# A change to a kernel

A Trainium2 kernel in raw Bass. Each change is traced through the code before it is run; then its result is given, and at the end why.

## The inputs

The reference program's inputs, by name, type and shape:

~~~text
L0_attn_hidden_states: float32 [8, 256, 256]
L0_attn_Wq: float32 [2048, 256]
L0_attn_Wk: float32 [8192, 256]
L0_attn_Wv: float32 [8192, 256]
L0_attn_conv_q: float32 [2048, 4]
L0_attn_conv_k: float32 [8192, 4]
L0_attn_conv_v: float32 [8192, 4]
L0_attn_Wf1: float32 [128, 256]
L0_attn_Wf2: float32 [2048, 128]
L0_attn_Wb: float32 [64, 256]
L0_attn_A_log: float32 [16]
L0_attn_dt_bias: float32 [2048]
L0_attn_Wg1: float32 [128, 256]
L0_attn_bg1: float32 [128]
L0_attn_Wg2: float32 [2048, 128]
L0_attn_bg2: float32 [2048]
L0_attn_onorm_w: float32 [128]
L0_attn_Wo: float32 [256, 2048]
L0_ffn_SU_ug: float32 [256]
L0_ffn_SU_dp: float32 [1024]
L0_ffn_Wscale_ug: float32 [2048]
L0_ffn_Wscale_dp: float32 [256]
L0_ffn_W_up: float32 [1024, 256]
L0_ffn_W_gate: float32 [1024, 256]
L0_ffn_W_down: float32 [256, 1024]
~~~

## The kernel

This version passes the check below. Parts that the changes do not touch are left out, as marked.

~~~python
from contextlib import ExitStack
import numpy as np
import concourse.bass as bass
from concourse import mybir
F32 = mybir.dt.float32
U32 = mybir.dt.uint32
ALU = mybir.AluOpType
ACT = mybir.ActivationFunctionType
P = 128
T = 256
D = 256
R = 4
INTER = 1024
SCALE = 128.0 ** -0.5
LN_SHIFT = 20
NBLK = 9
MUL, ADD, SUB, MAX = ALU.mult, ALU.add, ALU.subtract, ALU.max
C_ID, C_ONE, C_MEAN, C_RESET, C_BD, C_MD = 0, 128, 256, 384, 896, 928
# ... lines 19 to 22 left out
def constants():
# ... lines 24 to 33 left out
    ts, m = r % 8, (r % 32) // 8
# ... lines 35 to 48 left out
class Queue:
    def __init__(self, sem, serial=False):
        self.sem, self.n, self.items, self.last, self.seen = sem, 0, [], None, {}
        self.serial = serial
    def do(self, f):
        if self.serial and self.last is not None:
            self.wait(self.tok())
        self.last = [f, None]
        self.items.append(self.last)
    def tok(self):
        if self.last[1] is None:
            self.n += 1
            self.last[1] = (self.sem, 1, self.n)
        return self.last[1][0], self.last[1][2]
    def wait(self, *toks):
        for t in toks:
            if t is not None and self.seen.get(t[0].name, 0) < t[1]:
                self.seen[t[0].name] = t[1]
                self.items.append((t[0], t[1]))
    def flush(self):
        self.wait(self.tok())
# ... lines 70 to 77 left out
class Channel:
    def __init__(self, sem):
        self.sem, self.n = sem, 0
    def start(self, q, out, in_):
        self.n += 16
# ... lines 83 to 103 stand in the diff
    ctx = ExitStack()
    with ctx:
        def sem(name):
            return ctx.enter_context(nc.semaphore(name))
        pe, ac, dv, po, sp = (Queue(sem(f"s_{n}"), n in ("ac", "dv", "po")) for n in ("pe", "ac", "dv", "po", "sp"))
        chans = {}
        def dma(name, o, i):
            if name not in chans:
                chans[name] = Channel(sem(f"d_{name}"))
            return chans[name].start(sp, o, i)
# ... lines 114 to 124 left out
        bank = [ctx.enter_context(nc.psum_tensor(f"bank{i}", [P, 512], F32)) for i in range(8)]
        cs = ctx.enter_context(nc.sbuf_tensor("cs", [P, C_HAD], F32))
        ident = cs[:, C_ID:C_ID + P]
        ones = cs[:, C_ONE:C_ONE + P]
# ... lines 129 to 131 left out
        one_c = cs[:, C_SMALL + 2:C_SMALL + 3]
        def mm(o, l, r, start=True, stop=True):
            pe.do(lambda e: e.matmul(o, l, r, start=start, stop=stop, skip_group_check=True))
        def tr(o, i):
            pe.do(lambda e: e.transpose(o, i, ident))
        def act(o, i, f, bias=0.0, scale=1.0):
            if f == ACT.Copy:
                ac.do(lambda e: e.activation(o, i, f, scale=scale))
            else:
                ac.do(lambda e: e.activation(o, i, f, bias=bias, scale=scale))
        def tt(q, o, a, b, op):
            q.do(lambda e: e.tensor_tensor(o, a, b, op))
        def ts(q, o, a, s1, s2, op0, op1):
            if op1 is None:
                q.do(lambda e: e.tensor_scalar(o, a, s1, None, op0))
            else:
                q.do(lambda e: e.tensor_scalar(o, a, s1, s2, op0, op1))
        def stt(o, a, s, b, op0, op1):
            dv.do(lambda e: e.scalar_tensor_tensor(out=o, in0=a, scalar=s, in1=b, op0=op0, op1=op1))
# ... lines 151 to 169 left out
        def ffn(src, first):
            tctx = ExitStack()
            def sb(name, shape):
                return tctx.enter_context(nc.sbuf_tensor(f"{name}{int(first)}", shape, F32))
# ... lines 174 to 177 left out
            xn = sb("xn", [P, 4, D])
            xT = sb("xT", [P, 2, 512])
            x1 = sb("x1", [P, 2, 4, D])
# ... lines 181 to 207 left out
            if first:
                hd = sb("hd", [P, 2, P])
                had, nhad = hd[:, 0, :], hd[:, 1, :]
                pe.wait(t_wu, t_wd, dma("hd", hd[:, :, :], cst[:, C_HAD:C_END].rearrange("p (a c) -> p a c", a=2)))
# ... lines 212 to 231 left out
                sp.wait(t_wuh, t_wdh)
# ... lines 233 to 239 left out
                fg = sb("fg", [P, 2, 2, 512])
# ... lines 241 to 279 left out
            for n in range(NT):
                pr = n % 2
                if n + 1 < NT:
                    if n >= 1:
                        sp.wait(xfree)
# ... lines 285 to 314 left out
                sp.wait(xfree)
                dst = (x1_d if first else out).rearrange("(n j p) d -> n p j d", j=4, p=P)
# ... lines 317 to 343 left out
                sp.wait(ac.tok())
                dma(f"p{pr}", xnT_d[n], xT2[:, pr])
                dma(f"p{pr}", fg_d[n], fg[:, pr])
                x2tok[pr] = dma(f"p{pr}", beta_d.rearrange("(n j p) r -> n p j r", j=4, p=P)[n], bt[:, pr])
            barrier()
            for b in bfree:
                b.clear()
            tctx.close()
        def delta():
# ... lines 353 to 359 stand in the diff
            dtb = vc[:, H * 36:H * 37]
            bg2 = vc[:, H * 37:H * 38]
            alog = vc[:, H * 38:H * 39]
            onw = vc[:, H * 39:H * 39 + 1]
            posA = sb("posA", [P, H])
            negA = sb("negA", [P, H])
# ... lines 366 to 383 stand in the diff
            kexp = sb("kexp", [P, 2, 16, P])
            kdT = sb("kdT", [P, 2, 16, P])
            qn = sb("qn", [P, 2, 512])
            At = sb("At", [P, 2, 16, 32])
# ... lines 388 to 394 stand in the diff
            LZp = sb("LZp", [64, 32, 32])
            LT = sb("LT", [64, 256])
            Ztf = sb("Ztf", [P, 16, P])
            Zc = sb("Zc", [P, 16, 64])
            Ys = sb("Ys", [P, 8, 32])
            Y4 = sb("Y4", [P, 8, 64])
# ... lines 401 to 407 stand in the diff
            ac.wait(t_vc)
            act(posA[:, :], alog, ACT.Exp)
            dv.wait(t_vc, ac.tok())
            po.wait(ac.tok())
            ts(dv, negA[:, :], posA[:, :], -1.0, None, MUL, None)
            t_nega = dv.tok()
            zero(dv, Pd[:, :, :, :, :])
            zero(dv, Zc[:, :, :])
            zero(dv, Ztf[:, :, :])
            zero(po, LZ[:, :, :])
            t_zero = dv.tok()
            ac.wait(t_nega)
            sp.wait(t_zero)
# ... lines 421 to 440 stand in the diff
                tk["WO", s] = dma(f"WO{s % 2}", WO[:, s % 2, :], wo[h])
            def load_x(n):
                sp.wait(fr["xn"])
                dma("xn", xnT[:, :, :], xnT_d[n])
# ... lines 445 to 678 stand in the diff
                    s34 = bank[3][:, 0:480].rearrange("p (n c) -> p n c", n=4)
                    pd = Pd[:, b % 2]
                    dv.wait(t, fr["Pd"][b % 2])
                    def put(o, m, cols, d, c):
                        mk = cs[:, m:m + cols].bitcast(U32).rearrange("p (n c) -> p n c", c=c)
                        dv.do(lambda e: e.copy_predicated(o, mk, d.rearrange("p n (a c) -> p n a c", c=c)))
                    rows = pd.rearrange("p n i t -> p (n i) t")
                    dv.do(lambda e: e.copy_predicated(pd.rearrange("p n i t -> p n (i t)"),
                                                      cs[:, C_MD:C_M0].bitcast(U32).rearrange("p (n c) -> p n c", n=4),
                                                      src[:, :, 0:40]))
                    put(rows[:, :, 1:8:2], C_M0, 80, src[:, :, 40:60], 4)
                    put(pd.rearrange("p n i (a c b) -> p (n i a) c b", a=2, c=2)[:, :, 1, :], C_M1, 80,
# ... lines 691 to 697 stand in the diff
                       bd.unsqueeze(1).broadcast_to([P, 4, 4, 8]), MUL)
                    t_at = dv.tok()
                    ac.wait(t, t_pd)
                    ac.wait(fr["Pk"])
                    act(Pk[:, n, :].rearrange("p n (t i) -> p n i t", i=R), pd[:, :, 0:R, :], ACT.Copy)
                    fr["Pd"][b % 2] = ac.tok()
                    tk["Pk", s] = ac.tok()
                    for p in range(2):
                        q = slice(64 * p, 64 * p + 32)
                        act(E3[q, pr, n, :], s34[q, :, 0:32], ACT.Copy)
                    s4 = s34[0:64, :, 40:120].rearrange("p n (g c) -> p n g c", g=2)
                    act(E4[:, pr, n, :, :], s4[:, :, :, 0:32], ACT.Copy)
                    ac.wait(t_at)
                    for p in range(2):
                        q = slice(64 * p, 64 * p + 32)
                        act(At[q, pr, n, 16 * p + 8:16 * p + 16], s34[q, :, 32:40], ACT.Copy)
# ... lines 714 to 733 stand in the diff
                    sp.wait(tk["Pk", s])
                    fr["Pk"] = t = dma(f"m{pr}", m_d[pr].rearrange("n g r c -> (g r) n c"), Pk[:, :, :])
                    sp.wait(t, fr["LA"])
                    for i in range(R):
                        dma("la", LA[:, :, :].rearrange("l (t i) c -> l t i c", i=R)[:, :, i, :],
                            m_d[pr].rearrange("n g (i t) c -> (n g) i t c", i=R)[:, i])
                    bv = beta_d.rearrange("(m l t) (h i) -> m l t h i", l=64, t=8, i=R)
                    tk["LA", s] = dma("la", LB[:, :].rearrange("l (t i) -> l t i", i=R), bv[n, :, :, h, :])
                def solve():
                    po.wait(tk["LA", s], fr["LZ"])
# ... lines 744 to 757 left out
                    cp(po, LZp[:, :, :].rearrange("l r (i t) -> l r i t", i=R), zv)
                    po.flush()
                    cp(po, LA[:, :, :].rearrange("l c (i t) -> l c i t", i=R),
                       LZ[:, :, :].rearrange("l (t i) c -> l c i t", i=R))
                    tk["LZ", s] = po.tok()
                def back():
                    sp.wait(tk["LZ", s])
                    for q in range(2):
                        t = dma(f"z{pr}", z_d[pr, q].rearrange("n g r c -> (n g) r c"), (LZp, LA)[q][:, :, :])
                    fr["LZ"] = fr["LA"] = t
                    sp.wait(t, fr["Ztf"])
                    def rows(q, g, i):
                        return z_d[pr, q, :, g].rearrange("n (t i) c -> i t n c", i=R)[i]
                    for i in range(R):
                        for g in range(4):
                            k = slice(32 * g + 8 * i, 32 * g + 8 * i + 8)
                            tk["Ztf", s] = dma("zt", Ztf[k, :, 32 * g:32 * g + 32], rows(1, g, i))
                        for g, c in ((0, 0), (1, 32), (2, 0)):
                            k = slice(32 * g + 8 * i, 32 * g + 8 * i + 8)
                            tk["Zc", s] = dma("zc", Zc[k, :, c:c + 32], rows(0, g, i))
                return [send, solve, back]
            def stage_d(s):
                pr = s % 2
                steps = []
                bk = bank[4]
                for hb in range(2):
                    def first(hb=hb):
                        pe.wait(tk["Ztf", s], tk["Zc", s], tk["At", s], *fr["pD"])
                        for c in range(8):
                            u = 8 * hb + c
                            for p in range(2):
                                mm(bk[64 * p + 32:64 * p + 64, 32 * c:32 * c + 32], E3[64 * p:64 * p + 32, pr, u, :],
# ... lines 790 to 814 left out
                    def third(hb=hb):
                        pe.wait(*tk["W"])
# ... lines 817 to 834 left out
            def stage_e(s):
                pr = s % 2
                steps = []
                o_b = bank[7]
                def rhs(hb, c):
                    u = 8 * hb + c
                    b = bank[5 + hb]
                    if c == 0:
                        pe.wait(tk["v", s], tk["kexp", s], tk["qn", s], tk["kdT", s], tk["Z", s, hb], *fr["pO"])
                        dv.wait(tk["egl", s])
                    else:
                        pe.wait(fr["S"][hb])
# ... lines 847 to 852 left out
                def solve(hb, c):
# ... lines 854 to 860 left out
                def update(hb, c):
# ... lines 862 to 864 left out
                    if c < 7:
                        mm(b[:, 2 * P:3 * P], kdT[:, pr, u, :], Us[:, hb, :])
                        dv.wait(pe.tok())
# ... lines 868 to 874 stand in the diff
                    mm(o, Us[:, hb, :], At[:, pr, u, :], True, c == 0)
                    if c:
                        mm(o, S[:, hb, c % 2, :], qn[:, pr, 32 * u:32 * u + 32], False, True)
                    if c == 7 and hb == 1:
                        tk["o", s] = pe.tok()
                        fr["Ztf"] = pe.tok()
                for c in range(8):
                    for f in (rhs, solve, update):
                        for hb in range(2):
                            if f is update and c:
                                pass
                            steps.append(lambda f=f, hb=hb, c=c: f(hb, c))
                return steps
# ... lines 888 to 897 stand in the diff
                    mm(bank[i][:, :], mean1, o2[:, :])
# ... lines 899 to 911 stand in the diff
                    if h == 0:
                        dv.wait(tk["x1", n])
                    for q in range(2):
                        i = a_bank()
                        for j in range(2):
                            t0 = P * (2 * q + j)
                            mm(bank[i][:, D * j:D * j + D], o2[:, t0:t0 + P], WO[:, s % 2, :])
                        dv.wait(pe.tok())
                        xv = x1[:, 2 * q:2 * q + 2, :].rearrange("p j d -> p (j d)")
# ... lines 921 to 927 stand in the diff
                        sp.wait(dv.tok())
                        sp.wait(dma("x2", x2_d.rearrange("(n j p) d -> n p j d", j=4, p=P)[n], x1[:, :, :]))
# ... lines 930 to 939 stand in the diff
        delta()
        ffn(x2_d, False)
        block = ctx.enter_context(nc.Block())
        @block.sync
        def _(e):
            sp.run(e)
        @block.tensor
        def _(e):
            pe.run(e)
        @block.scalar
        def _(e):
            ac.run(e)
        @block.vector
        def _(e):
            dv.run(e)
        @block.gpsimd
        def _(e):
            po.run(e)
def kernel(**a):
    from concourse import bacc
    from concourse.bass_utils import run_bass_kernel_spmd
    f = np.ascontiguousarray
    g = {k: np.asarray(v) for k, v in a.items()}
    B = g["L0_attn_hidden_states"].shape[0]
    H = g["L0_attn_A_log"].shape[0]
    def halves(w):
        return w.T.reshape(2, P, -1).transpose(1, 0, 2)
    L = "L0_attn_"
# ... lines 968 to 978 stand in the diff
    vec = np.concatenate([conv, g[L + "dt_bias"].reshape(H, P).T, g[L + "bg2"].reshape(H, P).T,
                          np.broadcast_to(g[L + "A_log"], (P, H)), g[L + "onorm_w"].reshape(P, 1)], 1)
    N = "L0_ffn_"
    fvec = np.concatenate([g[N + "SU_ug"].reshape(2, P).T, g[N + "SU_dp"].reshape(8, P).T,
# ... lines 983 to 989 stand in the diff
        "wd": g[N + "W_down"].T.reshape(8, P, D).transpose(1, 0, 2),
        "fvec": fvec,
        "wsd": np.broadcast_to(g[N + "Wscale_dp"], (P, D)),
# ... lines 993 to 1000 stand in the diff
    build(nc, aps.pop("x"), out, **aps, B=B, H=H)
    r = run_bass_kernel_spmd(nc, [{f"in_{k}": v for k, v in arrays.items()}], core_ids=[0])
    return r.results[0]["out_0"].reshape(B, T, D)
~~~

## The check

Each version is built for the chip and then run in the instruction-level simulator with its race detector on. The run must end, and the outputs must be finite and agree with the reference within bounds. A version can fail by a data race, a semaphore race, a deadlock, NaN or inf, wrong values, a read of memory that it has not written, or a refusal by the build. The simulator fills memory that was never written with NaN and refuses most reads of bytes that still belong to an earlier tile.

## Change 1, to the kernel above

~~~diff
--- before.py
+++ after.py
@@ -83,21 +83,14 @@
         q.do(lambda e: e.dma_start(out, in_))
         q.last[1] = (self.sem, 16, self.n)
         return self.sem, self.n
-def merge(a, b, start):
-    a, b = list(a), list(b)
-    na, nb, j = len(a), len(b), 0
-    first = int(na * start)
-    for i, f in enumerate(a):
+def merge(*threads):
+    order = []
+    for k, (steps, first, last) in enumerate(threads):
+        for i, f in enumerate(steps):
+            order.append((first + (last - first) * (i + 0.5) / len(steps), k, i, f))
+    for _, _, _, f in sorted(order, key=lambda o: o[:3]):
         f()
-        if i >= first:
-            upto = (i + 1 - first) * nb // max(1, na - first)
-            while j < upto:
-                b[j]()
-                j += 1
-    while j < nb:
-        b[j]()
-        j += 1
-def build(nc, x, out, wall, wo, vec, wf1, wg1, wb, bg1, wu, wd, fvec, wsd, cst, B, H):
+def build(nc, x, out, wkq, wv, wo, vec, wf1, wg1, wb, bg1, wu, wd, fvec, wsd, cst, B, H):
     NT = B * T // 512
     NS = NT * H
     TOK = B * T
@@ -353,7 +346,8 @@
             tctx = ExitStack()
             def sb(name, shape):
                 return tctx.enter_context(nc.sbuf_tensor(name, shape, F32))
-            W = sb("W", [P, 2, NBLK * P + P])
+            WK = sb("WK", [P, 11 * P])
+            WV = sb("WV", [P, 9 * P])
             WO = sb("WO", [P, 2, D])
             vc = sb("vc", [P, H * 4 * NBLK + 3 * H + 1])
             cw = vc[:, 0:H * 4 * NBLK]
@@ -366,18 +360,18 @@
             x1 = sb("x1m", [P, 4, D])
             xnT = sb("xnTm", [P, 2, 512])
             fg = sb("fgm", [P, 2, 512])
-            kq = sb("kq", [P, 64, 5, 8])
+            KQ = sb("KQ", [P, 2, 64, 5, 8])
             acc = sb("acc", [P, 2, 512])
+            sq = sb("sq", [P, 512])
+            rn = sb("rn", [P, 2, 512])
             sp_t = sb("sp_t", [P, 512])
             C = sb("C", [P, 512])
-            dif = sb("dif", [P, 4, 256])
-            Fl = sb("Fl", [P, 5, 256])
+            F0 = sb("F0", [P, 256])
+            Fl = sb("Fl", [P, 4, 512])
             Fe = sb("Fe", [P, 2, 512])
-            X = sb("X", [P, 4, 32, 5, 8])
-            X0 = sb("X0", [P, 32, 5, 4])
-            sq, rn = (X[:, i].rearrange("p g i t -> p (g i t)")[:, 0:1024].rearrange("p (a c) -> p a c", a=2)
-                      for i in (2, 3))
-            kdec = sb("kdec", [P, 16, P])
+            X = sb("X", [P, 4, 16, 5, 8])
+            X0 = sb("X0", [P, 16, 5, 4])
+            kdec = sb("kdec", [P, 8, P])
             Pd = sb("Pd", [P, 2, 4, 5, 8])
             Pk = sb("Pk", [P, 16, 32])
             V = sb("V", [P, 2, 16, P])
@@ -388,7 +382,7 @@
             E3 = sb("E3", [P, 2, 16, 32])
             E4 = sb("E4", [64, 2, 16, 2, 32])
             sg = sb("sg", [P, 2, 512])
-            egl = sb("egl", [P, 2, 16])
+            egl = sb("egl", [P, 3, 16])
             LA = sb("LA", [64, 32, 32])
             LB = sb("LB", [64, 32])
             LZ = sb("LZ", [64, 32, 32])
@@ -401,7 +395,6 @@
             Rs = sb("Rs", [P, 2, P])
             Us = sb("Us", [P, 2, P])
             S = sb("S", [P, 2, 2, P])
-            oS = sb("oS", [P, 512])
             o2 = sb("o2", [P, 512])
             rs = sb("rs", [P, 512])
             t_vc = dma("vc", vc[:, :], vec)
@@ -421,20 +414,22 @@
             dv.flush()
             pa = [[], []]
             pcount = [0]
-            fr = {"acc": [None] * 2, "sq": [None] * 2, "rn": [None] * 2, "W": None, "WO": [None] * 2,
-                  "xn": None, "x1": None, "set": [[], []], "X": None, "kq": [], "kdec": None, "pB": [],
-                  "Pd": [None] * 2, "Pk": None, "F": None, "dif": None, "Fe": None, "C": [], "LA": None,
-                  "LZ": None, "Ztf": None, "pD": [], "S": [None, None], "pO": [], "og": None, "oS": None}
+            fr = {"acc": [None] * 2, "sq": None, "rn": [None] * 2, "WK": None, "WV": None, "WO": [None] * 2,
+                  "xn": None, "set": [[], []], "X": [None] * 5, "kq": [[], []], "kdec": None, "pB": [],
+                  "Pd": [None] * 2, "Pk": None, "F": [], "LA": None, "LZ": None, "Ztf": None, "pD": [],
+                  "S": [None, None], "pO": [], "og": None}
             tk = {}
             def a_bank():
                 i = pcount[0] % 2
                 pcount[0] += 1
                 pe.wait(*pa[i])
                 return i
-            def load_w(s):
-                h = s % H
-                sp.wait(fr["W"])
-                tk["W", s] = dma("W", W[:, :, :], wall[h])
+            def load_wk(s):
+                sp.wait(fr["WK"])
+                tk["WK", s] = dma("WK", WK[:, :], wkq[s % H])
+            def load_wv(s):
+                sp.wait(fr["WV"])
+                tk["WV", s] = dma("WV", WV[:, :], wv[s % H])
             def load_wo(s):
                 h = s % H
                 sp.wait(fr["WO"][s % 2])
@@ -445,234 +440,247 @@
                 tk["xn", n] = dma("xn", fg[:, :, :], fg_d[n])
             def load_x1(n):
                 tk["x1", n] = dma("x1", x1[:, :, :], x1_d.rearrange("(n j p) d -> n p j d", j=4, p=P)[n])
-            load_w(0)
+            load_x(0)
+            load_wk(0)
+            load_wv(0)
             load_wo(0)
             load_wo(1)
-            load_x(0)
             load_x1(0)
             def stage_a(s):
-                h, n, pr = s % H, s // H, s % 2
-                wv = W[:, :, 0:NBLK * P]
-                wf2 = W[:, 0, NBLK * P:NBLK * P + P]
-                wg2 = W[:, 1, NBLK * P:NBLK * P + P]
-                v, own = V[:, pr].rearrange("p u (g i t) -> p (u g) i t", g=4, i=R), fr["set"][pr]
-                kqf = kq[:, :, :, :].rearrange("p g i t -> p (g i t)")
                 steps = []
                 tap = {}
-                def start():
-                    pe.wait(tk["W", s], tk["xn", n])
-                    for q in (ac, dv, po):
-                        q.wait(*own)
-                steps.append(start)
-                def project(b):
+                blocks = [(s - 1, b) for b in range(5, NBLK) if s] + [(s, b) for b in range(5) if s < NS]
+                def project(j):
+                    u, b = blocks[j]
+                    h, n = u % H, u // H
+                    if b == 5:
+                        pe.wait(tk["WV", u])
+                    if b == 0:
+                        if u and u % H == 0:
+                            load_x(n)
+                        pe.wait(tk["WK", u], tk["xn", n])
                     i = a_bank()
                     for hf in range(2):
-                        mm(bank[i][:, :], wv[:, hf, P * b:P * b + P], xnT[:, hf, :], hf == 0, hf == 1)
+                        w = WK[:, (5 * hf + b) * P:(5 * hf + b + 1) * P] if b < 5 else \
+                            WV[:, (4 * hf + b - 5) * P:(4 * hf + b - 4) * P]
+                        mm(bank[i][:, :], w, xnT[:, hf, :], hf == 0, hf == 1)
                     t = pe.tok()
-                    a = acc[:, b % 2, :]
-                    ac.wait(t, fr["acc"][b % 2])
+                    a = acc[:, j % 2, :]
+                    ac.wait(t, fr["acc"][j % 2])
                     w = cw[:, (h * NBLK + b) * 4:(h * NBLK + b) * 4 + 4]
                     act(a, bank[i][:, :], ACT.Copy, scale=w[:, 3:4])
                     dv.wait(t, ac.tok())
                     av = a.rearrange("p (b t) -> p b t", b=2)
                     bv = bank[i][:, :].rearrange("p (b t) -> p b t", b=2)
-                    for j in (2, 1, 0):
-                        k = 3 - j
-                        if j < 2:
-                            dv.flush()
-                        stt(av[:, :, k:T], bv[:, :, 0:T - k], w[:, j:j + 1], av[:, :, k:T], MUL, ADD)
+                    for m in (2, 1, 0):
+                        k = 3 - m
+                        stt(av[:, :, k:T], bv[:, :, 0:T - k], w[:, m:m + 1], av[:, :, k:T], MUL, ADD)
                     pa[i] = [dv.tok()]
-                    tap[b] = dv.tok()
-                def silu(b):
+                    tap[j] = dv.tok()
+                def silu(j):
+                    u, b = blocks[j]
                     if b == 0:
-                        ac.wait(*fr["kq"])
-                    ac.wait(tap[b])
-                    dst = kq[:, :, b, :] if b < 5 else v[:, :, b - 5, :]
-                    act(dst, acc[:, b % 2, :].rearrange("p (g t) -> p g t", t=8), ACT.Silu)
-                    fr["acc"][b % 2] = ac.tok()
-                    if b == 4:
-                        tk["kqs", s] = ac.tok()
-                    if b == 8:
-                        tk["v", s] = ac.tok()
-                for b in range(NBLK + 1):
-                    if b < NBLK:
-                        steps.append(lambda b=b: project(b))
-                    if b >= 1:
-                        steps.append(lambda b=b: silu(b - 1))
+                        ac.wait(*fr["kq"][u % 2])
+                    if b == 5:
+                        ac.wait(*fr["set"][u % 2])
+                    ac.wait(tap[j])
+                    if b < 5:
+                        dst = KQ[:, u % 2, :, b, :]
+                    else:
+                        dst = V[:, u % 2].rearrange("p u (g i t) -> p (u g) i t", g=4, i=R)[:, :, b - 5, :]
+                    act(dst, acc[:, j % 2, :].rearrange("p (g t) -> p g t", t=8), ACT.Silu)
+                    fr["acc"][j % 2] = ac.tok()
+                    tk["kqs" if b < 5 else "v", u] = ac.tok()
+                def gate_in(u):
+                    h = u % H
+                    i = a_bank()
+                    mm(bank[i][:, :], WV[:, 8 * P:9 * P], fg[:, 1, :])
+                    fr["WV"] = fr["xn"] = pe.tok()
+                    dv.wait(pe.tok(), *fr["set"][u % 2])
+                    ts(dv, sg[:, u % 2, :], bank[i][:, :], bg2[:, h:h + 1], -80.0, ADD, MAX)
+                    pa[i] = [dv.tok()]
+                    tk["sg", u] = dv.tok()
+                    if u + 1 < NS:
+                        load_wv(u + 1)
+                def gate_out(u):
+                    g = sg[:, u % 2, :]
+                    ac.wait(tk["sg", u])
+                    act(g, g, ACT.Exp, scale=-1.0)
+                    dv.wait(ac.tok())
+                    ts(dv, g, g, 1.0, None, ADD, None)
+                    dv.do(lambda e: e.reciprocal(g, g))
+                    tk["sg", u] = dv.tok()
+                for j in range(len(blocks) + 1):
+                    if j < len(blocks):
+                        steps.append(lambda j=j: project(j))
+                    if j >= 1:
+                        steps.append(lambda j=j: silu(j - 1))
+                    if s and j == 3:
+                        steps.append(lambda: gate_in(s - 1))
+                steps.append(lambda: ac.do(lambda e: e.preload_act_table_set("natural_log_exp_and_others")))
+                if s == NS:
+                    return steps + [lambda: gate_out(s - 1)]
+                h, pr = s % H, s % 2
+                nA, pA = negA[:, h:h + 1], posA[:, h:h + 1]
+                kq = KQ[:, pr]
+                kqf = kq.rearrange("p g i t -> p (g i t)")
                 def decay():
                     i = a_bank()
-                    mm(bank[i][:, :], wf2, fg[:, 0, :])
+                    mm(bank[i][:, :], WK[:, 10 * P:11 * P], fg[:, 0, :])
+                    fr["WK"] = pe.tok()
                     t = pe.tok()
-                    ac.wait(t, fr["Fe"], *fr["C"])
-                    act(Fe[:, 0, :], bank[i][:, :], ACT.Abs, bias=dtb[:, h:h + 1])
+                    e = rn[:, 0, :]
+                    ac.wait(t, fr["rn"][0])
+                    act(e, bank[i][:, :], ACT.Abs, bias=dtb[:, h:h + 1])
                     ta = ac.tok()
-                    dv.wait(t, ta, *fr["C"])
+                    dv.wait(t, ta)
                     ts(dv, sp_t[:, :], bank[i][:, :], dtb[:, h:h + 1], 0.0, ADD, MAX)
-                    pa[i] = [ta, dv.tok()]
-                    ac.wait(ta)
-                    act(Fe[:, 0, :], Fe[:, 0, :], ACT.Exp, scale=-1.0)
-                    ac.flush()
-                    act(Fe[:, 0, :], Fe[:, 0, :], ACT.Ln, bias=one_c)
-                    dv.flush()
+                    pa[i] = [dv.tok()]
+                    act(e, e, ACT.Exp, scale=-1.0)
+                    act(e, e, ACT.Ln, bias=one_c)
                     dv.wait(ac.tok())
-                    tt(dv, sp_t[:, :], sp_t[:, :], Fe[:, 0, :], ADD)
-                    dv.flush()
+                    tt(dv, sp_t[:, :], sp_t[:, :], e, ADD)
+                    fr["rn"][0] = dv.tok()
                     dv.do(lambda e: e.tensor_tensor_scan(C[:, :], cs[:, C_RESET:C_RESET + 512], sp_t[:, :],
                                                          0.0, MUL, ADD))
                     tk["C", s] = dv.tok()
-                def gate():
-                    i = a_bank()
-                    mm(bank[i][:, :], wg2, fg[:, 1, :])
-                    fr["W"] = fr["xn"] = pe.tok()
-                    dv.wait(pe.tok())
-                    g = sg[:, pr, :]
-                    ts(dv, g, bank[i][:, :], bg2[:, h:h + 1], -80.0, ADD, MAX)
-                    pa[i] = [dv.tok()]
-                    ac.wait(dv.tok())
-                    act(g, g, ACT.Exp, scale=-1.0)
-                    dv.wait(ac.tok())
-                    ts(dv, g, g, 1.0, None, ADD, None)
-                    dv.flush()
-                    dv.do(lambda e: e.reciprocal(g, g))
-                    tk["sg", s] = dv.tok()
                     if s + 1 < NS:
-                        load_w(s + 1)
-                        if (s + 1) % H == 0:
-                            load_x((s + 1) // H)
+                        load_wk(s + 1)
                 def norm(j):
                     c = kqf[:, 512 * j:512 * j + 512]
-                    ac.wait(fr["sq"][j % 2], fr["X"])
-                    act(sq[:, j % 2, :], c, ACT.Square)
+                    ac.wait(fr["sq"])
+                    act(sq[:, :], c, ACT.Square)
                     i = a_bank()
                     pe.wait(ac.tok())
-                    mm(bank[i][:, :], ones, sq[:, j % 2, :])
-                    fr["sq"][j % 2] = pe.tok()
+                    mm(bank[i][:, :], ones, sq[:, :])
+                    fr["sq"] = pe.tok()
                     dv.wait(pe.tok())
                     r = rn[:, j % 2, :]
                     ts(dv, r, bank[i][:, :], 1e-24, None, MAX, None)
                     pa[i] = [dv.tok()]
                     ac.wait(dv.tok())
                     act(r, r, ACT.Ln, scale=float(2 ** LN_SHIFT))
-                    ac.flush()
                     act(r, r, ACT.Exp, scale=-0.5, bias=shift_c)
                     tk["rn", j] = ac.tok()
                 def scale(j):
                     c = kqf[:, 512 * j:512 * j + 512]
                     dv.wait(tk["rn", j])
                     tt(dv, c, c, rn[:, j % 2, :], MUL)
-                    if j == 4:
-                        tk["kq", s] = dv.tok()
-                steps.append(lambda: ac.wait(tk["kqs", s]))
+                    fr["rn"][j % 2] = dv.tok()
+                    tk["kq", s] = dv.tok()
+                def factors(l):
+                    if l == 0:
+                        ac.wait(tk["C", s], *fr["F"])
+                        act(Fe[:, 0, :], C[:, :], ACT.Exp, scale=nA)
+                        act(egl[:, s % 3, :], C[:, 31:512:32], ACT.Exp, scale=nA)
+                        act(F0[:, :], sp_t[:, 1:512:2], ACT.Exp, scale=nA)
+                        tk["F", 0] = tk["egl", s] = ac.tok()
+                        return
+                    d = rn[:, l % 2, :]
+                    dv.wait(fr["rn"][l % 2])
+                    if l < 5:
+                        b = 1 << l
+                        cv = C[:, :].rearrange("p (n b) -> p n b", b=2 * b)
+                        tt(dv, d.rearrange("p (n b) -> p n b", b=2 * b), cv,
+                           cv[:, :, b - 1:b].broadcast_to([P, 256 // b, 2 * b]), SUB)
+                        ac.wait(dv.tok())
+                        dvw = d.rearrange("p (n a b) -> p n a b", a=2, b=b)
+                        fvw = Fl[:, l - 1, :].rearrange("p (n a b) -> p n a b", a=2, b=b)
+                        act(fvw[:, :, 0, :], dvw[:, :, 0, :], ACT.Exp, scale=pA)
+                        act(fvw[:, :, 1, :], dvw[:, :, 1, :], ACT.Exp, scale=nA)
+                    else:
+                        cv = C[:, :].rearrange("p (n t) -> p n t", t=32)
+                        tt(dv, d.rearrange("p (n t) -> p n t", t=32),
+                           cv[:, :, 31:32].broadcast_to([P, 16, 32]), cv, SUB)
+                        ac.wait(dv.tok())
+                        act(Fe[:, 1, :], d, ACT.Exp, scale=nA)
+                    tk["F", l] = ac.tok()
+                    fr["rn"][l % 2] = ac.tok()
                 steps.append(decay)
                 for j in range(6):
                     if j < 5:
                         steps.append(lambda j=j: norm(j))
-                    if j == 0:
-                        steps.append(gate)
+                    if j == 0 and s:
+                        steps.append(lambda: gate_out(s - 1))
                     if j >= 1:
                         steps.append(lambda j=j: scale(j - 1))
+                for l in range(6):
+                    steps.append(lambda l=l: factors(l))
                 return steps
             def stage_b(s):
                 h, pr = s % H, s % 2
-                nA, pA = negA[:, h:h + 1], posA[:, h:h + 1]
+                kq = KQ[:, pr]
                 steps = []
-                def whole():
-                    ac.wait(tk["C", s])
-                    act(Fe[:, 0, :], C[:, :], ACT.Exp, scale=nA)
-                    t_e = ac.tok()
-                    act(egl[:, pr, :], C[:, 31:512:32], ACT.Exp, scale=nA)
-                    po.wait(tk["C", s], fr["Fe"])
-                    cv = C[:, :].rearrange("p (n t) -> p n t", t=32)
-                    tt(po, Fe[:, 1, :].rearrange("p (n t) -> p n t", t=32),
-                       cv[:, :, 31:32].broadcast_to([P, 16, 32]), cv, SUB)
-                    ac.wait(po.tok())
-                    act(Fe[:, 1, :], Fe[:, 1, :], ACT.Exp, scale=nA)
-                    tk["egl", s] = ac.tok()
-                    dv.wait(t_e)
+                def query():
+                    dv.wait(tk["kq", s], tk["F", 0], *fr["set"][pr])
                     stt(qn[:, pr, :].rearrange("p (g t) -> p g t", t=8), kq[:, :, 4, :], -1.0,
                         Fe[:, 0, :].rearrange("p (g t) -> p g t", t=8), MUL, MUL)
                     tk["qn", s] = dv.tok()
-                def spread():
-                    po.wait(tk["egl", s], tk["kq", s], fr["kdec"])
+                def spread(hb, what):
+                    po.wait(tk["F", 0], tk["F", 5], tk["kq", s], *fr["set"][pr])
                     def scaled(o, f):
-                        tt(po, o.rearrange("p u (g i t) -> p (u g) i t", g=4, i=R), kq[:, :, 0:R, :],
-                           f.rearrange("p (g t) -> p g t", t=8).unsqueeze(2).broadcast_to([P, 64, R, 8]), MUL)
-                    scaled(kdec[:, :, :], Fe[:, 1, :])
-                    tk["kdec", s] = po.tok()
-                    scaled(kexp[:, pr], Fe[:, 0, :])
-                    tk["kexp", s] = po.tok()
-                    fr["Fe"] = po.tok()
+                        f = f[:, T * hb:T * hb + T].rearrange("p (g t) -> p g t", t=8)
+                        tt(po, o.rearrange("p u (g i t) -> p (u g) i t", g=4, i=R),
+                           kq[:, 32 * hb:32 * hb + 32, 0:R, :], f.unsqueeze(2).broadcast_to([P, 32, R, 8]), MUL)
+                    if what == 0:
+                        po.wait(fr["kdec"])
+                        scaled(kdec[:, :, :], Fe[:, 1, :])
+                        tk["kdec", hb] = po.tok()
+                    else:
+                        scaled(kexp[:, pr, 8 * hb:8 * hb + 8], Fe[:, 0, :])
+                        tk["kexp", s] = po.tok()
                 def turn(j):
                     i = a_bank()
-                    pe.wait(tk["kdec", s])
+                    pe.wait(tk["kdec", j // 2])
                     for c in range(4):
-                        u = 4 * j + c
-                        tr(bank[i][:, P * c:P * c + P], kdec[:, u, :])
-                    if j == 3:
+                        tr(bank[i][:, P * c:P * c + P], kdec[:, 4 * (j % 2) + c, :])
+                    if j % 2:
                         fr["kdec"] = pe.tok()
-                    ac.wait(pe.tok())
+                    ac.wait(pe.tok(), *fr["set"][pr])
                     act(kdT[:, pr, 4 * j:4 * j + 4, :].rearrange("p n d -> p (n d)"), bank[i][:, :], ACT.Copy)
                     pa[i] = [ac.tok()]
                     tk["kdT", s] = ac.tok()
-                def factors(hb):
-                    c = C[:, T * hb:T * hb + T]
-                    po.wait(tk["C", s], fr["F"])
-                    for l in range(1, 5):
-                        b = 1 << l
-                        cv = c.rearrange("p (n b) -> p n b", b=2 * b)
-                        tt(po, dif[:, l - 1, :].rearrange("p (n b) -> p n b", b=2 * b), cv,
-                           cv[:, :, b - 1:b].broadcast_to([P, T // (2 * b), 2 * b]), SUB)
-                    ac.wait(po.tok(), tk["C", s], fr["X"])
-                    act(Fl[:, 0, 0:128], sp_t[:, T * hb + 1:T * hb + T:2], ACT.Exp, scale=nA)
-                    tk["F", 0] = ac.tok()
-                    for l in range(1, 5):
-                        b = 1 << l
-                        dvw = dif[:, l - 1, :].rearrange("p (n a b) -> p n a b", a=2, b=b)
-                        fvw = Fl[:, l, :].rearrange("p (n a b) -> p n a b", a=2, b=b)
-                        act(fvw[:, :, 0, :], dvw[:, :, 0, :], ACT.Exp, scale=pA)
-                        act(fvw[:, :, 1, :], dvw[:, :, 1, :], ACT.Exp, scale=nA)
-                        tk["F", l] = ac.tok()
-                    fr["F"] = ac.tok()
-                    if hb == 1:
-                        fr["C"] = [ac.tok(), po.tok()]
-                def levels(hb, l):
-                    kk = kq[:, 32 * hb:32 * hb + 32]
-                    dv.wait(tk["F", l], tk["kq", s], fr["X"])
+                def levels(q, l):
+                    kk = kq[:, 16 * q:16 * q + 16]
+                    dv.wait(tk["F", l], tk["kq", s], fr["X"][l])
                     if l == 0:
-                        f = Fl[:, 0, 0:128].rearrange("p (g t) -> p g t", t=4)
-                        tt(dv, X0[:, :, :, :], kk[:, :, :, 1:8:2], f.unsqueeze(2).broadcast_to([P, 32, 5, 4]), MUL)
+                        f = F0[:, 64 * q:64 * q + 64].rearrange("p (g t) -> p g t", t=4)
+                        tt(dv, X0[:, :, :, :], kk[:, :, :, 1:8:2], f.unsqueeze(2).broadcast_to([P, 16, 5, 4]), MUL)
                     else:
-                        f = Fl[:, l, :].rearrange("p (g t) -> p g t", t=8)
-                        tt(dv, X[:, l - 1], kk, f.unsqueeze(2).broadcast_to([P, 32, 5, 8]), MUL)
+                        f = Fl[:, l - 1, 128 * q:128 * q + 128].rearrange("p (g t) -> p g t", t=8)
+                        tt(dv, X[:, l - 1], kk, f.unsqueeze(2).broadcast_to([P, 16, 5, 8]), MUL)
                     tk["X", l] = dv.tok()
-                def products(u):
-                    ii, hb, gb = u % 4, u // 8, (u % 8) * 4
-                    if ii == 0:
-                        pe.wait(*fr["pB"])
-                    pe.wait(tk["X", 4], tk["X", 0])
-                    def keys(x):
-                        return x[:, 0:R, :].rearrange("p i t -> p (i t)")
-                    for g in range(4):
-                        o = bank[2][32 * g:32 * g + 32, 100 * ii:100 * ii + 100]
-                        k0 = kq[:, 32 * hb + gb + g]
-                        x1_, x2_ = X[:, 0, gb + g], X[:, 1, gb + g]
-                        mm(o[:, 0:40], keys(k0), k0.rearrange("p i t -> p (i t)"))
-                        mm(o[:, 40:60], keys(k0), X0[:, gb + g].rearrange("p i t -> p (i t)"))
-                        mm(o[:, 60:80], keys(x1_), x1_.rearrange("p i (a c b) -> p (i a) c b", a=2, c=2)[:, :, 1, :])
-                        mm(o[:, 80:100], keys(x2_), x2_[:, :, 4:8])
-                    for p in range(2):
-                        x3_, y3_ = X[:, 2, gb + 2 * p], X[:, 2, gb + 2 * p + 1]
-                        mm(bank[3][64 * p:64 * p + 32, 120 * ii:120 * ii + 40], keys(x3_),
-                           y3_.rearrange("p i t -> p (i t)"))
-                    for p in range(2):
-                        mm(bank[3][32 * p:32 * p + 32, 120 * ii + 40:120 * ii + 120], keys(X[:, 3, gb + p]),
-                           X[:, 3, gb + 2:gb + 4].rearrange("p g i t -> p (g i t)"))
-                    if u % 8 == 7:
-                        fr["X"] = pe.tok()
-                    if u == 15:
-                        fr["kq"] = [pe.tok(), tk["kexp", s], tk["qn", s]]
-                    if ii == 3:
-                        evacuate(u // 4, pe.tok())
+                def keys(x):
+                    return x[:, 0:R, :].rearrange("p i t -> p (i t)")
+                def products(q, l):
+                    if l == 0:
+                        pe.wait(tk["kq", s], *fr["pB"])
+                    pe.wait(tk["X", l])
+                    for ii in range(4):
+                        gb = 4 * ii
+                        o3 = bank[3][:, 120 * ii:120 * ii + 120]
+                        for g in range(4):
+                            o = bank[2][32 * g:32 * g + 32, 100 * ii:100 * ii + 100]
+                            k0 = kq[:, 16 * q + gb + g]
+                            x = X[:, max(l - 1, 0), gb + g]
+                            if l == 0:
+                                mm(o[:, 0:40], keys(k0), k0.rearrange("p i t -> p (i t)"))
+                                mm(o[:, 40:60], keys(k0), X0[:, gb + g].rearrange("p i t -> p (i t)"))
+                            elif l == 1:
+                                mm(o[:, 60:80], keys(x),
+                                   x.rearrange("p i (a c b) -> p (i a) c b", a=2, c=2)[:, :, 1, :])
+                            elif l == 2:
+                                mm(o[:, 80:100], keys(x), x[:, :, 4:8])
+                        for p in range(2):
+                            if l == 3:
+                                mm(o3[64 * p:64 * p + 32, 0:40], keys(X[:, 2, gb + 2 * p]),
+                                   X[:, 2, gb + 2 * p + 1].rearrange("p i t -> p (i t)"))
+                            if l == 4:
+                                mm(o3[32 * p:32 * p + 32, 40:120], keys(X[:, 3, gb + p]),
+                                   X[:, 3, gb + 2:gb + 4].rearrange("p g i t -> p (g i t)"))
+                    fr["X"][l] = pe.tok()
+                    if l == 4:
+                        evacuate(q, pe.tok())
                 def evacuate(b, t):
                     n = slice(4 * b, 4 * b + 4)
                     src = bank[2][:, 0:400].rearrange("p (n c) -> p n c", n=4)
@@ -691,7 +699,7 @@
                         src[:, :, 60:80], 2)
                     put(rows[:, :, 4:8], C_M2, 80, src[:, :, 80:100], 4)
                     t_pd = dv.tok()
-                    dv.flush()
+                    dv.wait(*fr["set"][pr])
                     bd = cs[:, C_BD:C_BD + 32].rearrange("p (g t) -> p g t", g=4)
                     tt(dv, At[:, pr, n, :].rearrange("p n (g t) -> p n g t", g=4),
                        pd[:, :, 4, :].unsqueeze(2).broadcast_to([P, 4, 4, 8]),
@@ -714,20 +722,26 @@
                     act(At[0:64, pr, n, 16:32].rearrange("p n (g t) -> p n g t", g=2), s4[:, :, :, 32:40], ACT.Copy)
                     fr["pB"] = [t_pd, ac.tok()]
                     tk["At", s] = ac.tok()
-                steps.append(whole)
-                steps.append(lambda: factors(0))
-                for l in range(5):
-                    steps.append(lambda l=l: levels(0, l))
-                steps.append(spread)
-                for u in range(16):
-                    if u == 8:
-                        steps.append(lambda: factors(1))
-                        for l in range(5):
-                            steps.append(lambda l=l: levels(1, l))
-                    steps.append(lambda u=u: products(u))
-                for j in range(4):
-                    steps.append(lambda j=j: turn(j))
-                return steps
+                def done():
+                    fr["kq"][pr] = [pe.tok(), tk["kexp", s], tk["qn", s]]
+                    fr["F"] = [tk["kexp", s], tk["qn", s], tk["X", 4]]
+                steps.append(lambda: spread(0, 0))
+                steps.append(lambda: spread(0, 1))
+                steps.append(query)
+                for q in range(4):
+                    for l in range(5):
+                        steps.append(lambda q=q, l=l: levels(q, l))
+                    for l in range(5):
+                        steps.append(lambda q=q, l=l: products(q, l))
+                    if q == 0:
+                        steps.append(lambda: turn(0))
+                        steps.append(lambda: turn(1))
+                        steps.append(lambda: spread(1, 0))
+                        steps.append(lambda: spread(1, 1))
+                    if q == 2:
+                        steps.append(lambda: turn(2))
+                        steps.append(lambda: turn(3))
+                return steps + [done]
             def stage_c(s):
                 h, n, pr = s % H, s // H, s % 2
                 def send():
@@ -868,7 +882,7 @@
                         if c == 0:
                             ts(dv, S[:, hb, 1, :], b[:, 2 * P:3 * P], -1.0, None, MUL, None)
                         else:
-                            stt(S[:, hb, (c + 1) % 2, :], S[:, hb, c % 2, :], egl[:, pr, u:u + 1], b[:, 2 * P:3 * P],
+                            stt(S[:, hb, (c + 1) % 2, :], S[:, hb, c % 2, :], egl[:, s % 3, u:u + 1], b[:, 2 * P:3 * P],
                                 MUL, SUB)
                         fr["S"][hb] = dv.tok()
                     o = o_b[:, 32 * u:32 * u + 32]
@@ -888,10 +902,8 @@
             def stage_f(s):
                 h, n, pr = s % H, s // H, s % 2
                 def square():
-                    ac.wait(tk["o", s], fr["oS"])
-                    act(oS[:, :], bank[7][:, :], ACT.Copy, scale=SCALE)
+                    ac.wait(tk["o", s], fr["og"])
                     act(o2[:, :], bank[7][:, :], ACT.Square, scale=SCALE)
-                    fr["pO"] = [ac.tok()]
                 def rstd():
                     i = a_bank()
                     pe.wait(ac.tok())
@@ -899,13 +911,11 @@
                     ac.wait(pe.tok())
                     act(rs[:, :], bank[i][:, :], ACT.Ln, bias=eps_c)
                     pa[i] = [ac.tok()]
-                    ac.flush()
                     act(rs[:, :], rs[:, :], ACT.Exp, scale=-0.5)
-                    dv.wait(ac.tok(), tk["sg", s], fr["og"])
-                    tt(dv, oS[:, :], oS[:, :], rs[:, :], MUL)
-                    dv.flush()
-                    stt(o2[:, :], oS[:, :], onw, sg[:, pr, :], MUL, MUL)
-                    fr["oS"] = dv.tok()
+                    dv.wait(ac.tok(), pe.tok(), tk["sg", s])
+                    stt(o2[:, :], bank[7][:, :], SCALE, rs[:, :], MUL, MUL)
+                    fr["pO"] = [dv.tok()]
+                    stt(o2[:, :], o2[:, :], onw, sg[:, pr, :], MUL, MUL)
                     fr["set"][pr] = [tk["o", s], dv.tok()]
                 def project():
                     pe.wait(dv.tok(), tk["WO", s])
@@ -921,7 +931,7 @@
                         tt(dv, xv, bank[i][:, :], xv, ADD)
                         pa[i] = [dv.tok()]
                     fr["WO"][s % 2] = pe.tok()
-                    fr["og"] = fr["oS"] = pe.tok()
+                    fr["og"] = pe.tok()
                     if s + 2 < NS:
                         load_wo(s + 2)
                     if h == H - 1:
@@ -930,10 +940,15 @@
                         if n + 1 < NT:
                             load_x1(n + 1)
                 return [square, rstd, project]
-            for s in range(NS + 1):
-                main = stage_a(s) + stage_b(s) + stage_c(s) if s < NS else []
-                tail = stage_d(s - 1) + stage_e(s - 1) + stage_f(s - 1) if s else []
-                merge(main, tail, 0.4)
+            for s in range(NS + 2):
+                threads = []
+                if s <= NS:
+                    threads.append((stage_a(s), 0.0, 1.0))
+                if 1 <= s <= NS:
+                    threads.append((stage_b(s - 1) + stage_c(s - 1), 0.0, 0.55))
+                if s >= 2:
+                    threads.append((stage_d(s - 2) + stage_e(s - 2) + stage_f(s - 2), 0.0, 0.97))
+                merge(*threads)
             barrier()
             tctx.close()
         ffn(x, True)
@@ -968,11 +983,12 @@
     wq = g[L + "Wq"].reshape(H, 1, P, D)
     wk = g[L + "Wk"].reshape(H, R, P, D)
     wv = g[L + "Wv"].reshape(H, R, P, D)
-    blocks = np.concatenate([wk, wq, wv], 1).reshape(H, NBLK * P, D)
-    proj = blocks.transpose(0, 2, 1).reshape(H, 2, P, NBLK * P).transpose(0, 2, 1, 3)
     wf2 = g[L + "Wf2"].reshape(H, P, P).transpose(0, 2, 1)
     wg2 = g[L + "Wg2"].reshape(H, P, P).transpose(0, 2, 1)
-    wall = np.concatenate([proj, np.stack([wf2, wg2], 2)], 3)
+    def lhs(w):
+        return w.reshape(H, -1, D).transpose(0, 2, 1).reshape(H, 2, P, -1).transpose(0, 2, 1, 3).reshape(H, P, -1)
+    wkq = np.concatenate([lhs(np.concatenate([wk, wq], 1)), wf2], 2)
+    wvg = np.concatenate([lhs(wv), wg2], 2)
     wo = g[L + "Wo"].reshape(D, H, P).transpose(1, 2, 0)
     conv = np.concatenate([g[L + "conv_k"].reshape(H, R, P, 4), g[L + "conv_q"].reshape(H, 1, P, 4),
                            g[L + "conv_v"].reshape(H, R, P, 4)], 1).transpose(2, 0, 1, 3).reshape(P, -1)
@@ -983,7 +999,7 @@
                            g[N + "Wscale_ug"].reshape(16, P).T], 1)
     arrays = {
         "x": g[L + "hidden_states"].reshape(B * T, D),
-        "wall": wall, "wo": wo, "vec": vec,
+        "wkq": wkq, "wv": wvg, "wo": wo, "vec": vec,
         "wf1": halves(g[L + "Wf1"]), "wg1": halves(g[L + "Wg1"]), "wb": halves(g[L + "Wb"]),
         "bg1": g[L + "bg1"].reshape(P, 1),
         "wu": np.concatenate([halves(g[N + "W_up"]), halves(g[N + "W_gate"])], 2),
@@ -993,8 +1009,6 @@
         "cst": constants(),
     }
     arrays = {k: f(v) for k, v in arrays.items()}
-    wall_shape = arrays["wall"].shape
-    assert wall_shape == (H, P, 2, NBLK * P + P)
     nc = bacc.Bacc("TRN2", target_bir_lowering=False, num_devices=1)
     aps = {k: nc.dram_tensor(f"in_{k}", v.shape, F32, kind="ExternalInput").ap() for k, v in arrays.items()}
     out = nc.dram_tensor("out_0", [B * T, D], F32, kind="ExternalOutput").ap()
~~~

### Trace

1. Hunks, in order.
 - `merge` becomes a position-sorted interleave of threads; the `build` arguments change.
 - `W` splits into `WK` (11·P) and `WV` (9·P). `kq` becomes the double buffer `KQ`. `sq`, `rn`, `F0` and a wider `Fl` appear; `dif` and `oS` go; `X`, `X0`, `kdec` shrink; `egl` gets 3 slots.
 - The `fr` entries and weight loaders change.
 - `stage_a(s)` now does V blocks of s-1, K/Q blocks of s, gates, norms and decay factors. `stage_b` works in quarters.
 - `egl` is indexed `s % 3`. `stage_f` reads `bank[7]` directly on Vector.
 - The main loop runs a(s), b+c(s-1), d+e+f(s-2). The host repacks the weights.
 - `LA`, `LZ`, `Ztf`, `Zc`, and `back()` are untouched.

2. Space, in floats per partition: +2560 (KQ), -2560 (X), -320 (X0), +1536 (sq, rn), -1024 (dif), +768 (Fl), +256 (F0), -1024 (kdec), +16 (egl), -512 (oS). The net is -304, so the footprint shrinks. The W split is 1408+1152 = 2560, as before.

3. Weight shapes. `lhs` of five blocks gives 2·640 columns, plus 128 for `wf2`: 1408 = 11·P. The slice `(5*hf + b)*P` covers 0..9 and decay uses block 10. V has 2·512+128 = 1152 = 9·P, with the gate at block 8. The names agree.

4. Can `xnT` be overwritten too early? For s ≥ 1, projects 0..3 are V blocks 5..8 of s-1. `gate_in` comes at j=3 and sets `fr["WV"] = fr["xn"] = pe.tok()`. Project 4 (b=0) then calls `load_x(n)` when `u % H == 0`, which waits on that token. Decay's fg read of the preceding step is earlier on TensorE, whose matmuls complete in program order. Closed by `sp.wait(fr["xn"])`.

5. `KQ` parity. Silu of s writes `KQ[:, s%2]` after `fr["kq"][s%2]`, set by `done()` of stage_b(s-2) in iteration s-1. Its PE token follows every product, and those products waited on `tk["X", l]`. The kexp token covers the Pool reads. No gap here.

6. Factors use tokens without an s key: `tk["F", l]`. Stage_a has 19+1+1+11+6 = 38 steps in a middle iteration, so factors(0) sits at 32.5/38 = 0.855. Stage_b has 50 steps and stage_c 3, so `done` sits at 0.55·49.5/53 = 0.514. Readers are emitted before the overwrite, and `ac.wait(tk["C", s], *fr["F"])` carries their tokens.

7. `rn` has three uses. Factors write it on Vector after `fr["rn"][l % 2]`. The next norm's Vector write waits on a PE token whose matmul waited on a later ScalarE token. ScalarE is a serial queue with explicit self-waits, so the factor reads have finished. The removed flushes are likewise covered by `if self.serial and self.last is not None`.

8. `egl[:, s%3]`: the writer in iteration s replaces s-3, read on Vector in iteration s-1. `ac.wait(tk["C", s])` is a later Vector token. Ordered.

9. The removed whole-queue wait on `own`: V silu waits at b=5, `query` makes Vector wait, `spread` makes Pool wait, and `gate_in` waits. E3/E4 writes in `evacuate` have `ac.wait(t, t_pd)`, where `t_pd` follows `query`'s wait. Covered.

10. stage_f: `dv.wait(ac.tok(), pe.tok(), tk["sg", s])` precedes overwriting `o2`, so the mean matmul has read it. One PSUM input and one SBUF input are legal for Vector. `fr["pO"] = [dv.tok()]` is taken after the `bank[7]` read. `square` waits for `fr["og"]`.

11. kdec halves: `spread(1, 0)` waits `fr["kdec"]`, set in turn(1), which precedes it. X quarters wait on `fr["X"][l]`. Banks 2 and 3 wait on `fr["pB"]` at l=0.

12. The table preload is an item on the serial ScalarE queue, so a token is attached to it. Whether the builder method returns an instruction is not printed; no verdict rests on it.

13. The single buffers `Ztf` and `Zc`. Writer: `back()` has `sp.wait(t, fr["Ztf"])`, then DMAs into `Ztf[k, :, 32*g:32*g+32]`. The free token is set only here, in stage_e: `if c == 7 and hb == 1: ... fr["Ztf"] = pe.tok()`. Is that token the preceding head's by the time `back()` is emitted?

14. Old schedule: a 32 + b 34 + c 3 = 69 main steps, first = 27, 42 steps carrying the tail. The tail is stage_d (several steps, partly unprinted) + 48 + 3, near 59. Before `back` at i=68, 41·59//42 = 57 tail steps had been emitted. The last `update` is index 55, so `fr["Ztf"]` already belonged to s-1, the immediate predecessor.

15. New schedule: `back` of s-1 is index 52 of 53, or index 51 counting `done` as 49, `send` 50, `solve` 51, `back` 52. Its position is 0.55·52.5/53 = 0.545. The last `update` of s-2 is near 0.97·55.5/59 = 0.91. `back` is therefore emitted first.
 - s=1: back(0) with no tail; `fr["Ztf"]` is None, harmless.
 - s=2: back(1) at 0.545 finds `fr["Ztf"]` still None, because stage_e(0) ends at 0.91. It loads head 1 over head 0.
 - s=3: back(2) waits only for head 0's token while head 1 is in use.
 - Last, s=NS: back(NS-1) waits for NS-3 while NS-2 is running.

16. Does another chain close this? `tk["LZ", s]` leads to Pool, then `tk["LA"]`, then the Pk copy on ScalarE. That may order stage_d work done before it. At 0.545 stage_e is about 0.545/0.97 = 56% through the tail, around c=4; updates for c=4..7 follow in emission. Nothing emitted earlier can wait for them, and sp has no later wait. Stage_e's solve lines (854 to 860) are left out; the printed release at c=7, hb=1, after `tk["o", s]`, places the declared end of `Ztf` use there, and `tk["Z", s, hb]` gates its start. Matmuls reading `Ztf` in these later chunks then overlap a DMA that nothing orders against them.

17. Deadlock: each wait names a token of an already emitted item, so all waits point backwards and no cycle forms. The stale token weakens ordering; it does not block.

18. Weighing: steps 2 to 11 close. Step 15 is certain in emission order as soon as NS ≥ 2; its one dependence is on the left-out solve lines reading `Ztf`, which the release point implies. Wrong values would follow, but the detector should meet the unordered DMA write against TensorE's read first. The forecast is a data race on `Ztf`.

Verdict before the run: it fails with a data race (chance of passing: 7 in 100).

### Result

The version failed with a data race.

~~~text
RaceCondition: Single-core race (core 0)
WRITE(Ztf) without proper synchronization with prior op READ(Ztf) which is PE instruction #1343, but this WRITE is only synchronized with PE instructions through #1339. The current op is SDMA packets on HWDGE queue of SP (qSPDynamicHW) engines 0,1,2,3,4,5,6,7 (#89 on engine 0).
Prior Instruction I-4670 :  PE Matmult out=[dt.float32@bank5_set+128:[[512, 128], [1, 128]]] in=[dt.float32@Rs_set:[[256, 128], [1, 128]], dt.float32@Ztf_set+512:[[2048, 128], [1, 128]]] start_tensor_calc=True stop_tensor_calc=True tile_size=(128, 128) tile_position=(0, 0)  update:S[s_pe]++1
Current Instruction I-185 :  SP DMACopy wait:S[d_z1]>=32 out=[dt.float32@Ztf_set:[[2048, 8], [128, 16], [1, 32]]] in=[dt.float32@z_d_set+196608:[[128, 8], [4096, 16], [1, 32]]] queue=qSPDynamicHW mode=Copy oob_is_err=True cce_op=AluOpType.bypass single_packet=False ant_dge_precooked=True  update:S[d_zt]+=16
~~~

## Trying a fix

Step 15 found it. The `Ztf` write on `d_zt` is `back`; the read, PE instruction #1343 into bank5, is the stage_e use still running when the stale token covers only #1339. A repair must emit `back` after the last `update`; `Zc` follows the same token.

~~~diff
--- before.py
+++ after.py
@@ -946,5 +946,7 @@
                     threads.append((stage_a(s), 0.0, 1.0))
                 if 1 <= s <= NS:
-                    threads.append((stage_b(s - 1) + stage_c(s - 1), 0.0, 0.55))
+                    cs_steps = stage_c(s - 1)
+                    threads.append((stage_b(s - 1) + cs_steps[:2], 0.0, 0.55))
+                    threads.append((cs_steps[2:], 0.97, 1.0))
                 if s >= 2:
                     threads.append((stage_d(s - 2) + stage_e(s - 2) + stage_f(s - 2), 0.0, 0.97))
~~~

`back` now stands at 0.985, while every tail step stands below 0.97, so `fr["Ztf"]` is the immediate predecessor's token, and the next iteration's `stage_d` still comes later. All waits keep pointing backwards, and no space is added. `send` and `solve` move slightly, still after `evacuate`. The remaining risk is a second fault in the rewritten stages or left-out lines that the early stop hid; the printed tokens for `KQ`, `rn` and `egl` look closed. Chance of passing: 86 in 100.

The patched version passed the check.

The run confirms that `back` after the last `update` removes the race; nothing was run on a chip. The patch cures the fault, but it moves the whole of `back`: its stores to `z_d`, which need no free `Ztf`, now also stand on SP behind the wait of `load_wo` in stage_f wherever that step loads one. Two clauses are false: "the stale token covers only #1339", since `fr["Ztf"]` was None and other waits ordered #1339; and "must emit `back`", since the reported fault needs only the `Ztf` loads after that head's last use. The lines that read `Zc` are left out, so whether its loads also need the later place is not shown.

## Why change 1 failed

`merge` calls the Python steps in position order, and `sp.wait(t, fr["Ztf"])` captures whatever token exists when it is emitted, None included. With a single copy of `Ztf`, that has to be the previous head's token. The old kernel had the same line, but its `back` came after that head's last `update`.

A chip would be exposed too (not run): by the Trainium skill's architecture overview, engines are ordered only through semaphores, and unsynced access to the same memory is a real hazard.

The trace in hindsight. The forecast was right. Step 15 decided it: at s=2, `back(1)` finds `fr["Ztf"]` None. The message bears this out, since `S[d_z1]>=32` is the first use of that channel. Step 16's "around c=4" matches the reader's `Ztf_set+512`, which is u=4. With eight stage_d steps, the last tail step emitted before `back` is `rhs` for hb=0, c=4, and the next are the `rhs` for hb=1 and then the `solve` that likely reads u=4.

One clause is false: step 15's "or index 51" contradicts its own count, which puts `back` at index 52. The position 0.545 uses 52, so nothing rests on the slip.

Steps 14 to 16 rested on the left-out stage_d steps and solve lines. The message confirms the `Ztf` read. Step 12's doubt about the preload did not stop the build, and the patched version, which keeps the preload, passed.

To carry over. When a change to a software pipeline's schedule moves a producer or a consumer, compare their emission positions for each reused buffer. A free token stored in a Python variable must already be set by the preceding user of that same copy when the wait is emitted, unless another chain of waits orders the two.
